# A change to a kernel

A Trainium2 kernel in Tile for eight cores. Each change is traced through the code before it is run; then its result is given, and at the end why.

## The inputs

From the reference program:

~~~python
kernel_name = 'mk_hybrid_d1_jaxref_r8_07c625'
~~~

The reference program's inputs, by name, type and shape, before any split over the cores:

~~~text
L0_attn_a_x: bfloat16 [16, 256, 128]
L0_attn_a_wq: bfloat16 [128, 128]
L0_attn_a_wk: bfloat16 [128, 128]
L0_attn_a_wv: bfloat16 [128, 128]
L0_attn_b_w_q: bfloat16 [16, 64, 128]
L0_attn_b_w_k: bfloat16 [16, 64, 128]
L0_attn_b_w_v: bfloat16 [16, 64, 128]
L0_attn_b_w_o: bfloat16 [1024, 128]
L0_ffn_W1: bfloat16 [8, 128, 512]
L0_ffn_b1: bfloat16 [8, 512]
L0_ffn_W2: bfloat16 [8, 512, 128]
L0_ffn_b2: bfloat16 [8, 128]
L0_ffn_Wr: bfloat16 [128, 8]
L0_ffn_br: bfloat16 [8]
~~~

## The kernel

This version passes the check below. Lines that stand in the diff are not repeated here, as marked.

~~~python
import math
from contextlib import ExitStack
import ml_dtypes
import numpy as np
import concourse.bass as bass
from concourse import mybir
from concourse.kernels.custom_comms.mesh import tile_mesh_allgather_device
F32 = mybir.dt.float32
F16 = mybir.dt.float16
BF16 = mybir.dt.bfloat16
ALU = mybir.AluOpType
ACTF = mybir.ActivationFunctionType
AX = mybir.AxisListType
PSUM = bass.MemoryType.PSUM
CAP = 128
def input_shard_spec():
    return {"L0_attn_a_x": (("core_a", "core_b", "hbm"), None, None)}
def _consts():
    i = np.arange(64, dtype=np.float32)
    theta = np.power(np.float32(10000.0), (-2.0 * (i - 1.0) / 128).astype(np.float32))
    ang = np.arange(256, dtype=np.float32)[:, None] * theta[None, :].astype(np.float32)
    cos, sin = np.cos(ang), np.sin(ang)
    ct = np.repeat(cos, 2, axis=1).T
    st = np.stack([sin, -sin], axis=-1).reshape(256, 128).T
# ... lines 25 to 34 stand in the diff
    x_in = ins["L0_attn_a_x"]
# ... lines 36 to 94 stand in the diff
        nc.gpsimd.iota(iot[:], [[1, 8 * CAP]], base=0, channel_multiplier=0, allow_small_or_imprecise_dtypes=True)
        iote = cp.tile([128, 8], F32, name="iote")
# ... lines 97 to 358 stand in the diff
        )
        nc.sync.dma_start(
            out=outs[0][:, :, :].rearrange("(r b) (p t) d -> p r b (t d)", r=8, t=2),
            in_=every[:].rearrange("p r (b f) -> p r b f", b=2),
        )
~~~

## The check

Each version is built for the chip and then run in the instruction-level simulator with its race detector on. The run must end, and the outputs must be finite and agree with the reference within bounds. A version can fail by a data race, a semaphore race, a deadlock, NaN or inf, wrong values, a read of memory that it has not written, or a refusal by the build. The simulator fills memory that was never written with NaN and refuses most reads of bytes that still belong to an earlier tile. Tile gives a tile its slot at its first write; tiles of one tag take their slots in the order in which the code first writes them, while other ready work may be reordered; a deadlock over slots is found when the kernel is built. The race detector takes semaphore waits and drains, with what follows from them, as order. Queue order serves between TensorE's matmuls and transposes, except in the row-tile case below; on another engine it does not order a compute instruction's write after an earlier compute instruction's read, whatever the distance. It also counts as data races, when nothing orders them, two engines on one PSUM bank and 32-partition quadrant, reads included; two matmuls from different row tiles of one tiling mode into one bank and quadrant; and two Pool instructions in which different Q7 cores both read or both write the same 16 partitions, the cores being counted from each operand's start partition. A wait on an engine's compute instruction covers its earlier compute instructions. Most reads of SBUF or PSUM bytes last written under another tensor's name are refused, padding included.

## Change 1, to the kernel above

~~~diff
--- before.py
+++ after.py
@@ -25,10 +25,11 @@
     rope = np.stack([ct, st], axis=1)
     perm = (np.arange(128)[None, :] * 2 + np.arange(2)[:, None]).reshape(-1)
     rope = rope[:, :, perm].astype(ml_dtypes.bfloat16)
+    p = np.arange(128)
     ident = np.eye(128, dtype=np.float32)
-    p = np.arange(128)
+    psw = ident[p ^ 1]
     triu = (p[:, None] < p[None, :]).astype(np.float32)
-    c16 = np.stack([ident, triu], axis=1).astype(ml_dtypes.bfloat16)
+    c16 = np.stack([ident, psw, triu], axis=1).astype(ml_dtypes.bfloat16)
     return rope, c16
 def kernel(tc, ins, outs):
     nc = tc.nc
@@ -36,59 +37,88 @@
     rope_np, c16_np = _consts()
     rope_d = nc.inline_tensor(rope_np, name="rope_tab")
     c16_d = nc.inline_tensor(c16_np, name="const16")
+    def after(later, earlier, why):
+        tc.add_manual_dep(
+            later.ins if hasattr(later, "ins") else later,
+            (earlier.ins if hasattr(earlier, "ins") else earlier).name,
+            mybir.DependencyInfo(mybir.DependencyClass.NoSync, mybir.DependencyReason.DATA),
+            reason=why,
+        )
     with ExitStack() as es:
         cp = es.enter_context(tc.tile_pool(name="consts", bufs=1))
         wp = es.enter_context(tc.tile_pool(name="work", bufs=2))
         sp = es.enter_context(tc.tile_pool(name="small", bufs=4))
         pp = es.enter_context(tc.tile_pool(name="psum", bufs=2, space=PSUM))
-        PB = {"st": 2, "mm": 2, "tp": 1, "y": 1}
+        PB = {"s": 2, "a": 2, "b": 1, "c": 1}
         def ptile(shape, dt, tag):
             return pp.tile(shape, dt, name=tag, tag=tag, bufs=PB[tag])
+        EXPSET = "natural_log_exp_and_others"
+        state = {"tab": nc.scalar.preload_act_table_set(EXPSET), "users": []}
+        def act(*args, **kw):
+            r = nc.scalar.activation(*args, **kw)
+            after(r, state["tab"], "table")
+            state["users"].append(r)
+            return r
+        def load_table(name):
+            r = nc.scalar.preload_act_table_set(name)
+            for u in state["users"]:
+                after(r, u, "table")
+            after(r, state["tab"], "table")
+            state["tab"], state["users"] = r, []
         x_raw = cp.tile([128, 2, 2, 128], BF16, name="x_raw")
-        nc.sync.dma_start(out=x_raw[:], in_=x_in[:, :, :].rearrange("b (p t) d -> p b t d", t=2))
-        c16 = cp.tile([128, 2, 128], BF16, name="c16")
+        c16 = cp.tile([128, 3, 128], BF16, name="c16")
+        wa_raw = cp.tile([128, 3, 128], BF16, name="wa_raw")
+        rope = cp.tile([128, 2, 256], BF16, name="rope")
+        xv = x_in[:, :, :].rearrange("b (p t) d -> p b t d", t=2)
+        nc.sync.dma_start(out=x_raw[:, 0, :, :], in_=xv[:, 0, :, :])
         nc.scalar.dma_start(out=c16[:], in_=c16_d[:, :, :])
-        ident, triu = c16[:, 0, :], c16[:, 1, :]
-        wa_raw = cp.tile([128, 3, 128], BF16, name="wa_raw")
+        nc.sync.dma_start(out=x_raw[:, 1, :, :], in_=xv[:, 1, :, :])
+        nc.scalar.dma_start(out=wa_raw[:, 1, :], in_=ins["L0_attn_a_wk"][:, :])
         nc.sync.dma_start(out=wa_raw[:, 0, :], in_=ins["L0_attn_a_wq"][:, :])
-        nc.scalar.dma_start(out=wa_raw[:, 1, :], in_=ins["L0_attn_a_wk"][:, :])
-        nc.sync.dma_start(out=wa_raw[:, 2, :], in_=ins["L0_attn_a_wv"][:, :])
-        rope = cp.tile([128, 2, 256], BF16, name="rope")
-        nc.scalar.dma_start(out=rope[:], in_=rope_d[:, :, :])
+        nc.scalar.dma_start(out=wa_raw[:, 2, :], in_=ins["L0_attn_a_wv"][:, :])
+        nc.sync.dma_start(out=rope[:], in_=rope_d[:, :, :])
+        ident, triu = c16[:, 0, :], c16[:, 2, :]
+        eps = cp.tile([128, 1], F32, name="eps")
+        nc.vector.memset(eps[:], 1e-5)
+        onesb = cp.tile([128, 128], BF16, name="onesb")
+        nc.vector.memset(onesb[:], 1.0)
+        va = cp.tile([128, 2, 2, 129], BF16, name="va")
+        nc.vector.memset(va[:, :, :, 128:129], 1.0)
+        brp = cp.tile([128, 4, 8], BF16, name="brp")
+        nc.gpsimd.memset(brp[:], 0.0)
+        bn = cp.tile([128, 640], BF16, name="bn")
+        nc.gpsimd.memset(bn[:], 0.0)
         wr = cp.tile([128, 8], BF16, name="wr")
         nc.sync.dma_start(out=wr[:], in_=ins["L0_ffn_Wr"][:, :])
-        brb = cp.tile([128, 8], BF16, name="brb")
-        nc.sync.dma_start(out=brb[:], in_=ins["L0_ffn_br"][:].partition_broadcast(128))
-        b1r = cp.tile([8, 512], BF16, name="b1r")
-        nc.sync.dma_start(out=b1r[:], in_=ins["L0_ffn_b1"][:, :])
-        b2p = cp.tile([128, 8, 128], BF16, name="b2p")
-        nc.gpsimd.memset(b2p[:], 0.0)
-        nc.sync.dma_start(out=b2p[0:1, :, :], in_=ins["L0_ffn_b2"][:, :].rearrange("(o e) d -> o e d", o=1))
+        nc.sync.dma_start(
+            out=brp[0:1, :, :],
+            in_=ins["L0_ffn_br"][:].rearrange("(o q e) -> o q e", o=1, q=1).to_broadcast([1, 4, 8]),
+        )
+        nc.sync.dma_start(out=bn[0:8, 0:512], in_=ins["L0_ffn_b1"][:, :])
+        nc.sync.dma_start(out=bn[0:8, 512:640], in_=ins["L0_ffn_b2"][:, :])
+        b1n = bn[:, 0:512].rearrange("e (p c) -> e c p", c=4)
+        b2n = bn[:, 512:640]
         w1 = cp.tile([128, 8, 512], BF16, name="w1")
         w2 = cp.tile([128, 8, 4, 128], BF16, name="w2")
         for h in range(2):
             s = slice(4 * h, 4 * h + 4)
             nc.sync.dma_start(out=w1[:, s, :], in_=ins["L0_ffn_W1"][s, :, :].rearrange("e d f -> d e f"))
+        wqk = cp.tile([128, 2, 8, 128], BF16, name="wqk")
+        for i, n in enumerate(["w_q", "w_k"]):
+            nc.sync.dma_start(out=wqk[:, i, :, :], in_=ins["L0_attn_b_" + n][:, :, :].rearrange("(j a) d c -> (a d) j c", a=2))
         for h in range(2):
             s = slice(4 * h, 4 * h + 4)
             nc.sync.dma_start(out=w2[:, s, :, :], in_=ins["L0_ffn_W2"][s, :, :].rearrange("e (p c) d -> p e c d", c=4))
-        wb_raw = cp.tile([128, 3, 8, 128], BF16, name="wb_raw")
-        for i, n in enumerate(["w_q", "w_k", "w_v"]):
-            nc.sync.dma_start(
-                out=wb_raw[:, i, :, :],
-                in_=ins["L0_attn_b_" + n][:, :, :].rearrange("h d c -> (h d) c").rearrange("(p i) c -> p i c", i=8),
-            )
+        wv_raw = cp.tile([128, 8, 128], BF16, name="wv_raw")
+        nc.sync.dma_start(
+            out=wv_raw[:],
+            in_=ins["L0_attn_b_w_v"][:, :, :].rearrange("h d c -> (h d) c").rearrange("(p i) c -> p i c", i=8),
+        )
         wo = cp.tile([128, 8, 128], BF16, name="wo")
         nc.sync.dma_start(out=wo[:], in_=ins["L0_attn_b_w_o"][:, :].rearrange("(j p) c -> p j c", p=128))
-        mhalf = cp.tile([128, 4], F32, name="mhalf")
-        nc.vector.memset(mhalf[:], -0.5)
-        e32 = cp.tile([128, 32], F32, name="e32")
-        nc.vector.memset(e32[:], math.e)
-        onesb = cp.tile([128, 128], BF16, name="onesb")
-        nc.vector.memset(onesb[:], 1.0)
-        row0 = cp.tile([128, 128], BF16, name="row0")
-        nc.gpsimd.memset(row0[:], 0.0)
-        nc.gpsimd.memset(row0[0:1, :], 1.0)
+        sel8 = cp.tile([128, 8, 128], BF16, name="sel8")
+        nc.gpsimd.tensor_copy(sel8[:], ident[:, 0:8].unsqueeze(2).to_broadcast([128, 8, 128]))
+        row0 = sel8[:, 0, :]
         ident16 = cp.tile([128, 128], F16, name="ident16")
         nc.gpsimd.tensor_copy(ident16[:], ident)
         iot = cp.tile([128, 8 * CAP], F16, name="iot")
@@ -97,262 +127,247 @@
         nc.gpsimd.iota(iote[:], [[CAP, 8]], base=0, channel_multiplier=1, allow_small_or_imprecise_dtypes=True)
         ebase = cp.tile([128, 4, 8], BF16, name="ebase")
         nc.gpsimd.iota(ebase[:], [[0, 4], [CAP, 8]], base=0, channel_multiplier=0, allow_small_or_imprecise_dtypes=True)
-        tieb = cp.tile([128, 4, 8], F32, name="tieb")
-        nc.gpsimd.iota(tieb[:], [[0, 4], [-1, 8]], base=8, channel_multiplier=0, allow_small_or_imprecise_dtypes=True)
         vb = cp.tile([128, 2, 2, 16, 65], BF16, name="vb")
         nc.gpsimd.memset(vb[:, :, :, :, 64:65], 1.0)
         waT = cp.tile([128, 5, 128], BF16, name="waT")
-        pt = ptile([128, 4, 128], BF16, "tp")
-        for i in range(3):
-            nc.tensor.transpose(pt[:, i, :], wa_raw[:, i, :], ident)
+        pw = ptile([128, 4, 128], F32, "a")
         for i in range(2):
-            nc.vector.tensor_copy(waT[:, 2 * i, :], pt[:, i, :])
-            src = pt[:, i, :].rearrange("p (i t) -> p i t", t=2)
-            dst = waT[:, 2 * i + 1, :].rearrange("p (i t) -> p i t", t=2)
-            nc.scalar.copy(dst[:, :, 0], src[:, :, 1])
-            nc.scalar.copy(dst[:, :, 1], src[:, :, 0])
-        nc.vector.tensor_copy(waT[:, 4, :], pt[:, 2, :])
-        wbT = cp.tile([128, 3, 1024], BF16, name="wbT")
-        def wb_transposes():
-            b1T = cp.tile([128, 4, 8], F32, name="b1T")
-            pt = ptile([128, 4, 128], BF16, "tp")
-            for c in range(4):
-                nc.tensor.transpose(pt[:, c, 0:8], b1r[:].rearrange("e (p c) -> e c p", c=4)[:, c, :], c16[0:8, 0, 0:8])
-            nc.vector.tensor_copy(b1T[:], pt[:, :, 0:8])
-            for i in range(3):
-                for g in range(2):
-                    pt = ptile([128, 4, 128], BF16, "tp")
-                    for j in range(4):
-                        nc.tensor.transpose(pt[:, j, :], wb_raw[:, i, 4 * g + j, :], ident)
-                    dst = wbT[:, i, :].rearrange("c (p i) -> c i p", i=8)[:, 4 * g : 4 * g + 4, :]
-                    if g == 0:
-                        nc.vector.tensor_copy(dst, pt[:])
-                    else:
-                        nc.scalar.copy(dst, pt[:])
-            return b1T
+            nc.tensor.matmul(pw[:, 2 * i : 2 * i + 2, :], wa_raw[:, i, :], c16[:, 0:2, :], start=True, stop=True)
+        nc.scalar.copy(waT[:, 0:2, :], pw[:, 0:2, :])
+        nc.scalar.copy(waT[:, 2:4, :], pw[:, 2:4, :])
+        pw2 = ptile([128, 128], F32, "a")
+        nc.tensor.matmul(pw2[:], wa_raw[:, 2, :], ident, start=True, stop=True)
+        nc.scalar.copy(waT[:, 4, :], pw2[:])
         xs = cp.tile([128, 2, 2, 128], F32, name="xs")
-        def layernorm(src, xn, n):
-            st = sp.tile([128, n, 6], F32, name=f"bnst{n}")
-            mv = sp.tile([128, n, 2], F32, name=f"mv{n}")
-            rs = sp.tile([128, n], F32, name=f"rstd{n}")
+        riA = cp.tile([128, 2, 2, 1], F32, name="riA")
+        riB = cp.tile([128, 2, 8, 4], F32, name="riB")
+        xt = [xs[:, b, t, :] for b in range(2) for t in range(2)]
+        def layernorm(src, xn):
+            n = len(src)
+            st = sp.tile([128, n, 6], F32, name="bnst")
+            mv = sp.tile([128, n, 2], F32, name="mv")
+            rs = sp.tile([128, n], F32, name="rstd")
             for t in range(n):
                 nc.vector.bn_stats(st[:, t, :], src[t])
+            for t in range(n):
                 nc.vector.bn_aggr(mv[:, t, :], st[:, t, :])
-            nc.vector.tensor_scalar_add(rs[:], mv[:, :, 1], 1e-5)
-            nc.gpsimd.tensor_tensor(rs[:], rs[:], mhalf[:, 0:n], ALU.pow)
+            act(rs[:], mv[:, :, 1], ACTF.Ln, bias=eps[:])
+            act(rs[:], rs[:], ACTF.Exp, scale=-0.5)
             for t in range(n):
                 nc.vector.tensor_scalar(xn[t], src[t], mv[:, t, 0:1], rs[:, t : t + 1], ALU.subtract, ALU.mult)
         def attn_a(b):
             xn = wp.tile([128, 2, 128], BF16, name="xna")
-            layernorm([x_raw[:, b, t, :] for t in range(2)], [xn[:, t, :] for t in range(2)], 2)
-            pt = ptile([128, 4, 128], BF16, "tp")
+            layernorm([x_raw[:, b, t, :] for t in range(2)], [xn[:, t, :] for t in range(2)])
+            pt = ptile([128, 2, 128], BF16, "c")
             for t in range(2):
                 nc.tensor.transpose(pt[:, t, :], xn[:, t, :], ident)
             xnT = wp.tile([128, 256], BF16, name="xnTa")
-            nc.vector.tensor_copy(xnT[:], pt[:, 0:2, :].rearrange("p a b -> p (a b)"))
-            p1 = ptile([128, 2, 512], F32, "st")
-            for i in range(2):
-                nc.tensor.matmul(p1[:, 0, 256 * i : 256 * i + 256], waT[:, 2 * i, :], xnT[:], start=True, stop=True)
-                nc.tensor.matmul(p1[:, 1, 256 * i : 256 * i + 256], waT[:, 2 * i + 1, :], xnT[:], start=True, stop=True)
+            nc.scalar.copy(xnT[:], pt[:].rearrange("p a b -> p (a b)"))
+            p1 = ptile([128, 2, 512], F32, "s")
+            for w in range(2):
+                for i in range(2):
+                    nc.tensor.matmul(p1[:, w, 256 * i : 256 * i + 256], waT[:, 2 * i + w, :], xnT[:], start=True, stop=True)
+            pv = ptile([128, 2, 128], F32, "a")
+            for t in range(2):
+                nc.tensor.matmul(pv[:, t, :], xnT[:, 128 * t : 128 * t + 128], waT[:, 4, :], start=True, stop=True)
+            nc.scalar.copy(va[:, b, :, 0:128], pv[:])
             t12 = wp.tile([128, 2, 2, 256], BF16, name="t12")
-            for i in range(2):
+            for w in range(2):
                 nc.vector.tensor_mul(
-                    t12[:, i, :, :],
-                    p1[:, i, :].rearrange("p (a c) -> p a c", a=2),
-                    rope[:, i : i + 1, :].to_broadcast([128, 2, 256]),
+                    t12[:, w, :, :],
+                    p1[:, w, :].rearrange("p (a c) -> p a c", a=2),
+                    rope[:, w : w + 1, :].to_broadcast([128, 2, 256]),
                 )
             qk = wp.tile([128, 2, 256], BF16, name="qk")
             nc.vector.tensor_add(qk[:], t12[:, 0, :, :], t12[:, 1, :, :])
-            pv = ptile([128, 2, 128], F32, "mm")
-            for t in range(2):
-                nc.tensor.matmul(pv[:, t, :], xnT[:, 128 * t : 128 * t + 128], waT[:, 4, :], start=True, stop=True)
-            v = wp.tile([128, 2, 128], BF16, name="va")
-            nc.scalar.copy(v[:], pv[:])
-            ps = ptile([128, 2, 256], F32, "mm")
-            for t in range(2):
-                nc.tensor.matmul(ps[:, t, :], qk[:, 0, 128 * t : 128 * t + 128], qk[:, 1, :], start=True, stop=True)
-            sc = 1.0 / math.sqrt(128.0)
-            mx = sp.tile([128, 2], F32, name="mxa")
-            nc.vector.tensor_reduce(mx[:], ps[:], AX.X, ALU.max)
-            nc.vector.tensor_scalar_mul(mx[:], mx[:], -sc)
+            ps = ptile([128, 2, 256], F32, "a")
+            for k in range(2):
+                nc.tensor.matmul(ps[:, k, :], qk[:, 1, 128 * k : 128 * k + 128], qk[:, 0, :], start=True, stop=True)
             P = wp.tile([128, 2, 256], BF16, name="Pa")
-            sm = sp.tile([128, 2], F32, name="sma")
-            for t in range(2):
-                nc.scalar.activation(P[:, t, :], ps[:, t, :], ACTF.Exp, bias=mx[:, t : t + 1], scale=sc, accum_out=sm[:, t : t + 1])
-            nc.vector.reciprocal(sm[:], sm[:])
-            ppt = ptile([128, 2, 256], BF16, "tp")
-            for k in range(2):
+            act(P[:], ps[:], ACTF.Exp, scale=1.0 / math.sqrt(128.0))
+            py = ptile([128, 2, 129], F32, "b")
+            for t in range(2):
+                for k in range(2):
+                    nc.tensor.matmul(py[:, t, :], P[:, k, 128 * t : 128 * t + 128], va[:, b, k, :], start=(k == 0), stop=(k == 1))
+            nc.vector.reciprocal(riA[:, b, :, :], py[:, :, 128:129])
+            for t in range(2):
+                nc.vector.scalar_tensor_tensor(
+                    xs[:, b, t, :], py[:, t, 0:128], riA[:, b, t, :], x_raw[:, b, t, :], ALU.mult, ALU.add
+                )
+        BT = cp.tile([128, 16, 128], BF16, name="BT")
+        wvT = cp.tile([128, 1024], BF16, name="wvT")
+        def prep_b():
+            for g in range(4):
+                pB = ptile([128, 4, 128], F32, "a")
+                for j in range(2):
+                    for a in range(2):
+                        r = slice(64 * a, 64 * a + 64)
+                        nc.tensor.matmul(pB[:, 2 * j + a, :], wqk[r, 0, 2 * g + j, :], wqk[r, 1, 2 * g + j, :], start=True, stop=True)
+                nc.scalar.copy(BT[:, 4 * g : 4 * g + 4, :], pB[:])
+            for g in range(2):
+                pt = ptile([128, 4, 128], BF16, "c")
+                for j in range(4):
+                    nc.tensor.transpose(pt[:, j, :], wv_raw[:, 4 * g + j, :], ident)
+                nc.scalar.copy(wvT[:].rearrange("c (p i) -> c i p", i=8)[:, 4 * g : 4 * g + 4, :], pt[:])
+        def bias_fill(e2):
+            ph = ptile([128, 2, 512], F32, "s")
+            for i in range(2):
+                for c in range(4):
+                    nc.tensor.matmul(ph[:, i, 128 * c : 128 * c + 128], b1n[:, c, :], sel8[:, 2 * e2 + i, :], start=(c == 0), stop=False)
+            return ph
+        def ffn(out, between=None):
+            xn = wp.tile([128, 4, 128], BF16, name="xnf")
+            xnT = wp.tile([128, 4, 128], BF16, name="xnTf")
+            pl = ptile([128, 4, 8], F32, "a")
+            plf = pl[:].rearrange("p t e -> p (t e)")
+            nc.tensor.matmul(plf, row0, brp[:].rearrange("p t e -> p (t e)"), start=True, stop=False)
+            for b in range(2):
+                layernorm(xt[2 * b : 2 * b + 2], [xn[:, 2 * b + t, :] for t in range(2)])
+                pt = ptile([128, 2, 128], BF16, "c")
                 for t in range(2):
-                    nc.tensor.transpose(ppt[:, k, 128 * t : 128 * t + 128], P[:, t, 128 * k : 128 * k + 128], ident)
-            PT = wp.tile([128, 2, 256], BF16, name="PTa")
-            nc.vector.tensor_copy(PT[:], ppt[:])
-            py = ptile([128, 2, 128], F32, "y")
-            for t in range(2):
-                for k in range(2):
-                    nc.tensor.matmul(py[:, t, :], PT[:, k, 128 * t : 128 * t + 128], v[:, k, :], start=(k == 0), stop=(k == 1))
-            for t in range(2):
-                nc.vector.scalar_tensor_tensor(xs[:, b, t, :], py[:, t, :], sm[:, t : t + 1], x_raw[:, b, t, :], ALU.mult, ALU.add)
-        xt = [xs[:, b, t, :] for b in range(2) for t in range(2)]
-        def ffn(b1T):
-            xn = wp.tile([128, 4, 128], BF16, name="xnf")
-            layernorm(xt, [xn[:, t, :] for t in range(4)], 4)
-            pt = ptile([128, 4, 128], BF16, "tp")
-            for t in range(4):
-                nc.tensor.transpose(pt[:, t, :], xn[:, t, :], ident)
-            xnT = wp.tile([128, 4, 128], BF16, name="xnTf")
-            nc.vector.tensor_copy(xnT[:], pt[:])
-            pl = ptile([128, 4, 8], F32, "y")
-            for t in range(4):
-                nc.tensor.matmul(pl[:, t, :], xnT[:, t, :], wr[:], start=True, stop=True)
-            lg = sp.tile([128, 4, 8], F32, name="lg")
-            nc.vector.tensor_add(lg[:], pl[:], brb[:].unsqueeze(1).to_broadcast([128, 4, 8]))
+                    nc.tensor.transpose(pt[:, t, :], xn[:, 2 * b + t, :], ident)
+                nc.scalar.copy(xnT[:, 2 * b : 2 * b + 2, :], pt[:])
+                for t in range(2 * b, 2 * b + 2):
+                    nc.tensor.matmul(pl[:, t, :], xnT[:, t, :], wr[:], start=False, stop=(t == 3))
             mx = sp.tile([128, 4], F32, name="mxl")
-            nc.vector.tensor_reduce(mx[:], lg[:], AX.X, ALU.max)
+            nc.vector.tensor_reduce(mx[:], pl[:], AX.X, ALU.max)
             mxb = mx[:].unsqueeze(2).to_broadcast([128, 4, 8])
-            eq = sp.tile([128, 4, 8], F32, name="eq")
-            nc.vector.tensor_tensor(eq[:], lg[:], mxb, ALU.is_equal)
-            nc.vector.tensor_mul(eq[:], eq[:], tieb[:])
-            m2 = sp.tile([128, 4], F32, name="m2")
-            nc.vector.tensor_reduce(m2[:], eq[:], AX.X, ALU.max)
             oh = sp.tile([128, 4, 8], BF16, name="oh")
-            nc.vector.tensor_tensor(oh[:], eq[:], m2[:].unsqueeze(2).to_broadcast([128, 4, 8]), ALU.is_equal)
-            pr = ptile([128, 4, 8], F32, "y")
+            nc.vector.tensor_tensor(oh[:], pl[:], mxb, ALU.is_equal)
+            pr = ptile([128, 4, 8], F32, "a")
             ohf = oh[:].rearrange("p t e -> p (t e)")
             prf = pr[:].rearrange("p t e -> p (t e)")
-            nc.tensor.matmul(prf, triu, ohf, start=True, stop=False)
-            nc.tensor.matmul(prf, row0[:], ebase[:].rearrange("p t e -> p (t e)"), start=False, stop=False)
+            nc.tensor.matmul(prf, row0, ebase[:].rearrange("p t e -> p (t e)"), start=True, stop=False)
+            nc.tensor.matmul(prf, triu, ohf, start=False, stop=False)
             for k in range(1, 4):
                 nc.tensor.matmul(prf[:, 8 * k : 32], onesb[:], ohf[:, 0 : 32 - 8 * k], start=False, stop=(k == 3))
+            lg = sp.tile([128, 4, 8], F32, name="lg")
+            nc.vector.tensor_tensor(lg[:], pl[:], mxb, ALU.subtract)
+            act(lg[:], lg[:], ACTF.Exp)
+            load_table("gelu_and_others")
             sel = sp.tile([128, 4, 8], F32, name="sel")
             nc.vector.tensor_mul(sel[:], pr[:], oh[:])
             pos = sp.tile([128, 4], F32, name="pos")
             nc.vector.tensor_reduce(pos[:], sel[:], AX.X, ALU.add)
+            posb = sp.tile([128, 4, 128], F16, name="posb")
+            nc.gpsimd.tensor_copy(posb[:], pos[:].unsqueeze(2).to_broadcast([128, 4, 128]))
             Pm = wp.tile([128, 4, 8 * CAP], BF16, name="Pm", bufs=1)
-            for t in range(4):
-                nc.vector.tensor_scalar(Pm[:, t, :], iot[:], pos[:, t : t + 1], None, ALU.is_equal)
-            lg2 = sp.tile([128, 4, 8], F32, name="lg2")
-            nc.vector.tensor_tensor(lg2[:], lg[:], mxb, ALU.subtract)
-            nc.gpsimd.tensor_tensor(lg2[:], e32[:].rearrange("p (t e) -> p t e", e=8), lg2[:], ALU.pow)
-            gt = sp.tile([128, 4], F32, name="gt")
-            nc.vector.tensor_reduce(gt[:], lg2[:], AX.X, ALU.add)
-            nc.vector.reciprocal(gt[:], gt[:])
-            px = ptile([128, 2, 512], F32, "st")
             xsT = wp.tile([128, 8 * CAP], BF16, name="xsT", bufs=1)
+            px = ptile([128, 2, 512], F32, "s")
             for h in range(2):
+                hs = slice(512 * h, 512 * h + 512)
                 for t in range(4):
-                    nc.tensor.matmul(px[:, h, :], xn[:, t, :], Pm[:, t, 512 * h : 512 * h + 512], start=(t == 0), stop=(t == 3))
-                if h == 0:
-                    nc.vector.tensor_copy(xsT[:, 0:512], px[:, 0, :])
-                else:
-                    nc.scalar.copy(xsT[:, 512:1024], px[:, 1, :])
-            posb = sp.tile([128, 4, 128], F16, name="posb")
-            nc.vector.tensor_copy(posb[:], pos[:].unsqueeze(2).to_broadcast([128, 4, 128]))
-            pb = ptile([128, 4, 128], F32, "mm")
+                    nc.vector.tensor_scalar(Pm[:, t, hs], iot[:, hs], pos[:, t : t + 1], None, ALU.is_equal)
+                for t in range(4):
+                    nc.tensor.matmul(px[:, h, :], xn[:, t, :], Pm[:, t, hs], start=(t == 0), stop=(t == 3))
+                nc.scalar.copy(xsT[:, 512 * h : 512 * h + 256], px[:, h, 0:256])
+                nc.vector.tensor_copy(xsT[:, 512 * h + 256 : 512 * h + 512], px[:, h, 256:512])
+            pb = ptile([128, 4, 128], F32, "c")
             for t in range(4):
                 nc.tensor.matmul(pb[:, t, :], posb[:, t, :], ident16[:], start=True, stop=True)
             posr = wp.tile([128, 512], F16, name="posr", bufs=1)
             nc.scalar.copy(posr[:], pb[:].rearrange("p a b -> p (a b)"))
+            gt = sp.tile([128, 4], F32, name="gt")
             PT = wp.tile([128, 8, 4, 128], BF16, name="PTm", bufs=1)
-            for e in range(8):
-                nc.vector.tensor_scalar(PT[:, e, :, :].rearrange("p a b -> p (a b)"), posr[:], iote[:, e : e + 1], None, ALU.is_equal)
             ysl = wp.tile([128, 8, 128], BF16, name="ysl", bufs=1)
+            po = ptile([128, 4, 128], F32, "b")
             for e2 in range(4):
-                ph = ptile([128, 2, 512], F32, "st")
+                ph = bias_fill(e2)
                 h = wp.tile([128, 2, 4, CAP], BF16, name="h")
-                py = ptile([128, 2, 128], F32, "mm")
                 for i in range(2):
                     e = 2 * e2 + i
                     w1e = w1[:, e, :].rearrange("d (p c) -> d c p", c=4)
                     for c in range(4):
-                        nc.tensor.matmul(ph[:, i, 128 * c : 128 * c + 128], w1e[:, c, :], xsT[:, CAP * e : CAP * e + CAP], start=True, stop=True)
+                        nc.tensor.matmul(ph[:, i, 128 * c : 128 * c + 128], w1e[:, c, :], xsT[:, CAP * e : CAP * e + CAP], start=False, stop=(c == 3))
+                    act(h[:, i, :, :].rearrange("p c s -> p (c s)"), ph[:, i, :], ACTF.Gelu)
+                    nc.vector.tensor_scalar(PT[:, e, :, :].rearrange("p a b -> p (a b)"), posr[:], iote[:, e : e + 1], None, ALU.is_equal)
+                for i in range(2):
+                    e = 2 * e2 + i
+                    py = ptile([128, 128], F32, "a")
+                    nc.tensor.matmul(py[:], sel8[:, e, :], b2n, start=True, stop=False)
                     for c in range(4):
-                        nc.scalar.activation(h[:, i, c, :], ph[:, i, 128 * c : 128 * c + 128], ACTF.Gelu, bias=b1T[:, c, e : e + 1])
-                    for c in range(4):
-                        nc.tensor.matmul(py[:, i, :], h[:, i, c, :], w2[:, e, c, :], start=(c == 0), stop=False)
-                    nc.tensor.matmul(py[:, i, :], row0[:], b2p[:, e, :], start=False, stop=True)
-                nc.vector.tensor_copy(ysl[:, 2 * e2 : 2 * e2 + 2, :], py[:])
-            po = ptile([128, 4, 128], F32, "y")
+                        nc.tensor.matmul(py[:], h[:, i, c, :], w2[:, e, c, :], start=False, stop=(c == 3))
+                    nc.vector.tensor_copy(ysl[:, e, :], py[:])
+                for i in range(2):
+                    e = 2 * e2 + i
+                    for t in range(4):
+                        nc.tensor.matmul(po[:, t, :], PT[:, e, t, :], ysl[:, e, :], start=(e == 0 and t == 0), stop=(e == 7 and t == 3))
+                if e2 == 0:
+                    nc.vector.tensor_reduce(gt[:], lg[:], AX.X, ALU.add)
+                    nc.vector.reciprocal(gt[:], gt[:])
+            load_table(EXPSET)
             for t in range(4):
-                for e in range(8):
-                    nc.tensor.matmul(po[:, t, :], PT[:, e, t, :], ysl[:, e, :], start=(e == 0), stop=(e == 7))
-            return po, gt
-        def attn_b():
-            xn = wp.tile([128, 4, 128], BF16, name="xnf")
-            layernorm(xt, [xn[:, t, :] for t in range(4)], 4)
-            pt = ptile([128, 4, 128], BF16, "tp")
-            for t in range(4):
+                nc.vector.scalar_tensor_tensor(out[t], po[:, t, :], gt[:, t : t + 1], xt[t], ALU.mult, ALU.add)
+        def attn_b(b):
+            xn = wp.tile([128, 2, 128], BF16, name="xnb")
+            layernorm(xt[2 * b : 2 * b + 2], [xn[:, t, :] for t in range(2)])
+            pt = ptile([128, 2, 128], BF16, "c")
+            for t in range(2):
                 nc.tensor.transpose(pt[:, t, :], xn[:, t, :], ident)
-            xnT = wp.tile([128, 2, 256], BF16, name="xnTb", bufs=1)
-            for b in range(2):
-                nc.vector.tensor_copy(xnT[:, b, :].rearrange("d (p t) -> d t p", t=2), pt[:, 2 * b : 2 * b + 2, :])
-            xnf = xnT[:].rearrange("d b t -> d (b t)")
-            qT = wp.tile([128, 8, 512], BF16, name="qT", bufs=1)
-            kT = wp.tile([128, 8, 512], BF16, name="kT", bufs=1)
-            yT = wp.tile([128, 8, 2, 256], BF16, name="yT", bufs=1)
-            for b in range(2):
+            xnT = wp.tile([128, 256], BF16, name="xnTb")
+            nc.scalar.copy(xnT[:].rearrange("d (p t) -> d t p", t=2), pt[:])
+            G = wp.tile([128, 16, 256], BF16, name="G")
+            yT = wp.tile([128, 8, 256], BF16, name="yT")
+            def g_proj(j):
+                pg = ptile([128, 2, 256], F32, "b")
+                for i in range(2):
+                    nc.tensor.matmul(pg[:, i, :], BT[:, 2 * j + i, :], xnT[:], start=True, stop=True)
+                if j % 2 == 0:
+                    nc.vector.tensor_copy(G[:, 2 * j : 2 * j + 2, :], pg[:])
+                else:
+                    nc.scalar.copy(G[:, 2 * j : 2 * j + 2, :], pg[:])
+            def v_proj(tt, g):
+                pv = ptile([128, 512], F32, "a")
+                nc.tensor.matmul(pv[:], xnT[:, 128 * tt : 128 * tt + 128], wvT[:, 512 * g : 512 * g + 512], start=True, stop=True)
+                dst = vb[:, b, tt, 8 * g : 8 * g + 8, 0:64]
+                src = pv[:].rearrange("p (h d) -> p h d", d=64)
+                if tt == 0:
+                    nc.vector.tensor_copy(dst, src)
+                else:
+                    nc.scalar.copy(dst, src)
+            g_proj(0)
+            for g in range(2):
                 for tt in range(2):
-                    for g in range(2):
-                        pv = ptile([128, 512], F32, "mm")
-                        nc.tensor.matmul(pv[:], xnT[:, b, 128 * tt : 128 * tt + 128], wbT[:, 2, 512 * g : 512 * g + 512], start=True, stop=True)
-                        dst = vb[:, b, tt, 8 * g : 8 * g + 8, 0:64]
-                        src = pv[:].rearrange("p (h d) -> p h d", d=64)
-                        if g == 0:
-                            nc.vector.tensor_copy(dst, src)
-                        else:
-                            nc.scalar.copy(dst, src)
+                    v_proj(tt, g)
+            g_proj(1)
             for j in range(8):
-                pq = ptile([128, 512], F32, "mm")
-                nc.tensor.matmul(pq[:], wbT[:, 0, 128 * j : 128 * j + 128], xnf, start=True, stop=True)
-                nc.vector.tensor_copy(qT[:, j, :], pq[:])
-                pk = ptile([128, 512], F32, "mm")
-                nc.tensor.matmul(pk[:], wbT[:, 1, 128 * j : 128 * j + 128], xnf, start=True, stop=True)
-                nc.scalar.copy(kT[:, j, :], pk[:])
-                for b in range(2):
-                    ps = ptile([128, 2, 512], F32, "st")
-                    for i in range(2):
-                        r = slice(64 * i, 64 * i + 64)
-                        o = 256 * b
-                        nc.tensor.matmul(ps[:, i, 0:256], kT[r, j, o : o + 128], qT[r, j, o : o + 256], start=True, stop=True)
-                        nc.tensor.matmul(ps[:, i, 256:384], kT[r, j, o + 128 : o + 256], qT[r, j, o + 128 : o + 256], start=True, stop=True)
-                    PT = wp.tile([128, 2, 3, 128], BF16, name="PTb", bufs=4)
-                    nc.scalar.activation(
-                        PT[:].rearrange("p h a b -> p h (a b)"), ps[:, :, 0:384], ACTF.Exp, scale=0.125
-                    )
-                    for i in range(2):
-                        dg = PT[:, i, 0:3:2, :]
-                        nc.gpsimd.affine_select(dg, dg, [[0, 2], [1, 128]], ALU.is_ge, 0.0, base=0, channel_multiplier=-1)
-                    py = ptile([128, 2, 2, 65], F32, "y")
-                    for i in range(2):
-                        h = 2 * j + i
-                        nc.tensor.matmul(py[:, 0, i, :], PT[:, i, 0, :], vb[:, b, 0, h, :], start=True, stop=True)
-                        nc.tensor.matmul(py[:, 1, i, :], PT[:, i, 1, :], vb[:, b, 0, h, :], start=True, stop=False)
-                        nc.tensor.matmul(py[:, 1, i, :], PT[:, i, 2, :], vb[:, b, 1, h, :], start=False, stop=True)
-                    ri = sp.tile([128, 2, 2, 1], F32, name="ri")
-                    nc.vector.reciprocal(ri[:], py[:, :, :, 64:65])
-                    yb = wp.tile([128, 2, 2, 64], BF16, name="yb", bufs=4)
-                    nc.vector.tensor_mul(yb[:], py[:, :, :, 0:64], ri[:].to_broadcast([128, 2, 2, 64]))
-                    pt = ptile([128, 4, 128], BF16, "tp")
-                    for qt in range(2):
-                        nc.tensor.transpose(pt[:, qt, :], yb[:, qt, :, :].rearrange("p a b -> p (a b)"), ident)
-                    nc.vector.tensor_copy(yT[:, j, b, :], pt[:, 0:2, :].rearrange("p a b -> p (a b)"))
-            for b in range(2):
-                po = ptile([128, 2, 128], F32, "mm")
-                yv = yT[:, :, b, :].rearrange("p j (q t) -> p j t q", t=2)
-                for t in range(2):
-                    for j in range(8):
-                        nc.tensor.matmul(po[:, t, :], yv[:, j, t, :], wo[:, j, :], start=(j == 0), stop=(j == 7))
-                nc.vector.tensor_add(xs[:, b, :, :], po[:], xs[:, b, :, :])
+                ps = ptile([128, 2, 512], F32, "s")
+                nc.tensor.matmul(ps[:, 0, :], xnT[:, 0:128], G[:, 2 * j : 2 * j + 2, :], start=True, stop=True)
+                nc.tensor.matmul(ps[:, 1, 0:256], xnT[:, 128:256], G[:, 2 * j : 2 * j + 2, 128:256], start=True, stop=True)
+                P = wp.tile([128, 6, 128], BF16, name="Pb", bufs=4)
+                act(P[:].rearrange("p a b -> p (a b)"), ps[:].rearrange("p a b -> p (a b)")[:, 0:768], ACTF.Exp, scale=0.125)
+                for dg in (P[:, 0:4:2, :], P[:, 4:6, :]):
+                    nc.gpsimd.affine_select(dg, dg, [[0, 2], [1, 128]], ALU.is_ge, 0.0, base=0, channel_multiplier=-1)
+                if j + 2 < 8:
+                    g_proj(j + 2)
+                py = ptile([128, 2, 2, 65], F32, "a")
+                for i in range(2):
+                    h = 2 * j + i
+                    nc.tensor.matmul(py[:, 0, i, :], P[:, 2 * i, :], vb[:, b, 0, h, :], start=True, stop=True)
+                    nc.tensor.matmul(py[:, 1, i, :], P[:, 2 * i + 1, :], vb[:, b, 0, h, :], start=True, stop=False)
+                    nc.tensor.matmul(py[:, 1, i, :], P[:, 4 + i, :], vb[:, b, 1, h, :], start=False, stop=True)
+                ri = riB[:, b, j, :].rearrange("p (q i o) -> p q i o", i=2, o=1)
+                nc.vector.reciprocal(ri, py[:, :, :, 64:65])
+                yb = wp.tile([128, 2, 2, 64], BF16, name="yb", bufs=4)
+                nc.vector.tensor_mul(yb[:], py[:, :, :, 0:64], ri.to_broadcast([128, 2, 2, 64]))
+                pt = ptile([128, 2, 128], BF16, "c")
+                for qt in range(2):
+                    nc.tensor.transpose(pt[:, qt, :], yb[:, qt, :, :].rearrange("p a b -> p (a b)"), ident)
+                nc.vector.tensor_copy(yT[:, j, :], pt[:].rearrange("p a b -> p (a b)"))
+            po = ptile([128, 2, 128], F32, "b")
+            yv = yT[:].rearrange("p j (q t) -> p j t q", t=2)
+            for t in range(2):
+                for j in range(8):
+                    nc.tensor.matmul(po[:, t, :], yv[:, j, t, :], wo[:, j, :], start=(j == 0), stop=(j == 7))
+            nc.vector.tensor_add(xs[:, b, :, :], po[:], xs[:, b, :, :])
         for b in range(2):
             attn_a(b)
-        b1T = wb_transposes()
-        po, gt = ffn(b1T)
-        for t in range(4):
-            nc.vector.scalar_tensor_tensor(xt[t], po[:, t, :], gt[:, t : t + 1], xt[t], ALU.mult, ALU.add)
-        attn_b()
-        po, gt = ffn(b1T)
+        ffn(xt)
+        prep_b()
+        for b in range(2):
+            attn_b(b)
         mine = cp.tile([128, 4, 128], BF16, name="mine")
-        for t in range(4):
-            nc.vector.scalar_tensor_tensor(mine[:, t, :], po[:, t, :], gt[:, t : t + 1], xt[t], ALU.mult, ALU.add)
+        ffn([mine[:, t, :] for t in range(4)])
         every = cp.tile([128, 8, 512], BF16, name="every")
         tile_mesh_allgather_device(
             tc, every[:], mine[:].rearrange("p t d -> p (t d)"), "R p f -> S p R f", replica_groups=[list(range(8))]
~~~

### Trace

1. The hunks in order.
   - `_consts`: adds `psw = ident[p ^ 1]`; `c16` becomes three planes.
   - `after`: NoSync edges. Tags become s, a, b, c with 2, 2, 1, 1 buffers. `act` and `load_table` chain ACT table loads.
   - Loads: `x_raw` split in two; `brp`, `bn`, `wqk`, `wv_raw`, `va`, `eps` are new; `sel8` replaces `row0`.
   - `waT` comes from matmuls against ident and psw. `layernorm` uses Ln and Exp on ACT in place of pow on Pool.
   - `attn_a`: scores come out transposed, and a ones column gives the sums.
   - `prep_b`: `BT` is made from `wqk` through `pB` in tag a, and `wvT` through tag c.
   - `ffn`: biases enter as matmuls; `po` accumulates per expert in tag b.
   - `attn_b(b)`: projects through `BT` into `G`, one batch per call.

2. PSUM space. "s" tiles are [128, 2, 512] F32, 4 KiB, so 2 banks; two buffers take 4 banks. "a" takes 2 × 1 (largest 2 KiB: `pw`, `ps`, `pB`, v_proj's `pv`). "b" takes 1 (`pg`, `po`), "c" takes 1 (`pb` is 2 KiB). The sum is 8 of 8. Space closes.

3. Does `waT` still hold the pair-swapped weights? `matmul(pw[:, 2i:2i+2, :], wa_raw[:, i, :], c16[:, 0:2, :])` gives `wa[n, m]` in the first plane and `wa[n^1, m]` in the second, which the two old strided copies wrote. For i = 1 the planes are 2 and 3, and `attn_a` reads `waT[:, 2 * i + w, :]`. `triu` moved to plane 2 and is read there. Each `start=True` clears bits in the bank but not data, and neither output is accumulated onto later. Values agree.

4. Are the padded operands written before use? `brp` and `bn` are memset whole, then row 0 and rows 0:8 are overwritten by DMA; the WAW goes to Tile. `sel8[k, e, m] = ident[k, e]`, so `row0` is one on partition 0 only. `row0` against `brp` yields br in all 32 columns. `b1n[:, c, :]` has element (e, p) = b1[e, 4p + c], matching `w1e`'s "(p c)" split. `va`'s column 128 is memset before `py` reads 129 columns. All closed.

5. PSUM bits in `ffn`. `pl`: one `start=True` over all 32 columns, then `start=False` onto 8 columns at a time: addition. `ph[:, i, :]`: c = 0 starts and clears bank i, c = 1..3 find clear bits and overwrite, then w1's matmuls add. `po`: e = 0, t = 0 starts; t = 1..3 at e = 0 overwrite; e = 1..7 add. The t matmuls of one e depend on the same `PT[:, e]` instruction and the same `ysl[:, e, :]`. The Trainium skill allows this form: `first_mm` only on the first matmul, with disjoint columns. All operands there span 128 partitions, so there is only one row tile.

6. Slots in `ffn`. `pl` holds one "a" slot, `pr` the other. `pl`'s last reader is the subtract into `lg`; `pr`'s is `sel`. Both precede the first `py`. Tag b holds only `po` from e = 0 to the final scalar_tensor_tensor. Tag c cycles two `pt`, then `pb`. `ph` alternates over two s slots, each freed by its Gelu pair. No cycle shows.

7. ACT tables. Is Gelu ever run under the Exp set? `load_table` follows all users and the last load, and each `act` follows the current load. `nc.scalar.copy` is untracked, but copy is in every set. In-place `rs` and `lg` are plain dependences for Tile. No fault.

8. `attn_a`. `ps[:, k, :]` has keys on partitions; `py[:, t, :]` accumulates k = 0, 1 before t = 1 starts, so the second start clears only finished bits. `riA` divides by column 128. Scores are exponentiated without a maximum; overflow needs a scaled score near 88, and the inputs' scale is not shown. It stays a minor doubt.

9. `prep_b`, first trip, g = 0. `pB = ptile([128, 4, 128], F32, "a")` is 4 × 128 × 4 = 2048 bytes: exactly one bank. The loop issues:
   - j = 0, a = 0: `r = 0:64`, writes `pB[:, 0, :]`.
   - j = 0, a = 1: `r = 64:128`, writes `pB[:, 1, :]`.
   - j = 1, a = 0: `r = 0:64`, writes `pB[:, 2, :]`.
   - j = 1, a = 1: `r = 64:128`, writes `pB[:, 3, :]`.

   Numerically each block is Wq[h]ᵀWk[h] with h = 4g + 2j + a, which is what `BT` wants.

10. Which PE tiles run these? K is 64 in both operands, starting at partition 0 or 64; M is 128, so the output covers all four quadrants. The Trainium skill, in its TensorE page, takes the row tile from where the operands start in SBUF. So a = 0 runs on row tile 0 and a = 1 on row tile 64, of the same tiling mode, both into one bank and the same quadrants. Are they ordered? Both need only `wqk` and the one `pB` slot, and nothing between them waits on the other's completion. Tile gives two TensorE instructions queue order only.

11. Does queue order suffice? The Trainium skill's PSUM page says that different row tiles may not access the same bank at the same time, that software must keep them apart, and that the chip raises a collision or gives wrong sums. Disjoint columns do not help, because the conflict is by bank × quadrant. The check lists two matmuls from different row tiles of one tiling mode into one bank and quadrant as a data race. Is there a contrast in the old code? Its 64-row matmuls wrote `ps[:, i, ...]` of a [128, 2, 512] tile, 2 KiB per i, so each row tile had its own bank. The new `pB` lost that separation.

12. Middle and last trips. At g = 2 and g = 3 the same four-matmul pattern repeats in whichever "a" slot is free. The slot wait for `BT`'s scalar copy orders trips using one slot, but not a = 0 against a = 1 inside a trip. The conflict occurs in all four trips, on every core.

13. `attn_b`. `pg` uses `BT[:, 2j+i, :]` over full K = 128, and `ps` uses `xnT` over full K = 128, so no row tiling remains there. P blocks are 2i + qt for key tile 0 and 4 + i for key tile 1; the diagonals 0, 2 and 4, 5 are the ones masked. One b slot serves `pg`, each freed by its copy, then `po`. The indices hold.

14. Weighing. Numbers, slots and PSUM bits hold; the overflow in step 8 is only possible. The conflict in steps 9 to 11 does not depend on the inputs, and nothing in the printed code orders the pair. The forecast is a data race reported at `pB` in `prep_b`, between the 0:64 and 64:128 matmuls.

Verdict before the run: it fails with a data race (chance of passing: 5 in 100).

### Result

The version failed with a data race.

~~~text
concourse.bass_interp.WorkerRaceCondition: Worker process crashed during simulation: 1 (exit code 1), 2 (exit code 1), 3 (exit code 1), 4 (exit code 1), 5 (exit code 1), 6 (exit code 1), 7 (exit code 1), 8 (exit code 1)
Worker 1 raised bass_rust.PsumBankConflict: PSUM bank conflict (core 0): PE WRITE(a_535) and the earlier PE WRITE(a_535) both use PSUM bank 0, partitions 0-31, and nothing orders them: the earlier instruction is PE instruction #396 and engine PE is only synchronized with PE instructions through #378. PSUM collision: two Tensor Engine matmuls from different row tiles (stationary operands at SBUF partitions 0 and 64, tiling mode 64x128) write the same PSUM bank quadrant (partitions 0-127 and 0-127) without ordering. The PE array runs different row tiles of one tiling mode concurrently; on trn2 t [cut]
Prior Instruction I-536 :  PE Matmult wait:S[DMAHW6_88]>=32 out=[dt.float32@a_535_set:[[512, 128], [1, 128]]] in=[dt.bfloat16@wqk_137_set+1024:[[2048, 64], [1, 128]], dt.bfloat16@wqk_137_set:[[2048, 64], [1, 128]]] start_tensor_calc=True stop_tensor_calc=True tile_size=(64, 128) tile_position=(0, 0) ldweights=False  layer=timed_kernel
Current Instruction I-537 :  PE Matmult out=[dt.float32@a_535_set+128:[[512, 128], [1, 128]]] in=[dt.bfloat16@wqk_137_set+132096:[[2048, 64], [1, 128]], dt.bfloat16@wqk_137_set+131072:[[2048, 64], [1, 128]]] start_tensor_calc=True stop_tensor_calc=True tile_size=(64, 128) tile_position=(64, 0) ldweights=False  layer=timed_kernel
Prior Instruction Traceback:
File "kernel.py", line 366, in kernel
prep_b()
File "kernel.py", line 205, in prep_b
nc.tensor.matmul(pB[:, 2 * j + a, :], wqk[r, 0, 2 * g + j, :], wqk[r, 1, 2 * g + j, :], start=True, stop=True)
~~~

## Trying a fix

Steps 9 to 11 found this fault. I-536 (`tile_position=(0, 0)`) and I-537 (`tile_position=(64, 0)`) are the j = 0 pair writing `pB`, here `a_535`, in PSUM bank 0. Give each row tile its own PSUM tile; tag "a" already has two one-bank slots.

~~~diff
--- before.py
+++ after.py
@@ -199,10 +199,10 @@
         def prep_b():
             for g in range(4):
-                pB = ptile([128, 4, 128], F32, "a")
-                for j in range(2):
-                    for a in range(2):
-                        r = slice(64 * a, 64 * a + 64)
-                        nc.tensor.matmul(pB[:, 2 * j + a, :], wqk[r, 0, 2 * g + j, :], wqk[r, 1, 2 * g + j, :], start=True, stop=True)
-                nc.scalar.copy(BT[:, 4 * g : 4 * g + 4, :], pB[:])
+                for a in range(2):
+                    pB = ptile([128, 2, 128], F32, "a")
+                    r = slice(64 * a, 64 * a + 64)
+                    for j in range(2):
+                        nc.tensor.matmul(pB[:, j, :], wqk[r, 0, 2 * g + j, :], wqk[r, 1, 2 * g + j, :], start=True, stop=True)
+                    nc.scalar.copy(BT[:, 4 * g + a : 4 * g + 4 : 2, :], pB[:])
             for g in range(2):
                 pt = ptile([128, 4, 128], BF16, "c")
~~~

Each `pB` is written from one row tile only, and a slot passes to the other row tile only after the ScalarE copy that waited for its matmuls. Blocks j land at `BT` index 4g + 2j + a, as before. The tile takes 1 KiB, so PSUM stays at 8 banks, and no slot is held across another allocation. All other printed matmuls span 128 partitions. The remaining risk is a second fault in the large change, such as wrong values or another bank conflict. Chance of passing: 82 in 100.

The patched version passed the check.

The run confirms that with one row tile per `pB` the conflict is gone, and outputs agree within bounds; the patched version was not run on a chip. The patch cures the fault: the two row tiles can still run side by side, in different banks. It gives up the single copy per trip of `g`: eight half-size copies replace four. No other printed matmul takes a 64-partition slice, so no other place needs mending.

## Why change 1 failed

The rule, from the Trainium skill's PSUM page and the check's text, is that software must separate the writes of different row tiles of one tiling mode into one bank and quadrant. Before the change the `kT` and `qT` matmuls had that separation, since each `i` wrote its own 2 KiB plane. On a chip the fault is real too: the same page measured error 1004 at 4 or more fp32 columns per matmul, and each here writes 128.

The trace in hindsight. The forecast was right, on the true cause and the very pair. Steps 9 to 11 decided it and hold. Step 12's count of four trips matches `for g in range(4)`; the failing run shows only the first pair. The doubt in step 8 about a missing maximum rested on input scales not printed; the failing run does not settle it, but the patched version leaves `attn_a` alone and passed, so the check's inputs do not overflow there.

To carry over. When a change adds matmuls on partition slices such as 0:64 and 64:128, check that outputs of different row tiles of one tiling mode do not share a PSUM bank and quadrant, or that a wait or an explicit drain separates them. A PSUM tile, and so a bank, for each row tile is one way; disjoint columns in one bank and quadrant do not help.
